# A change to a kernel

A Trainium2 kernel in raw Bass. Each change is traced through the code before it is run; then its result is given, and at the end why.

## The inputs

From the reference program:

~~~python
kernel_name = 'mk_gnn_resnorm_d1_gnn_r8_8d9e11'
_drawn_inputs = setup_inputs
def setup_inputs(seed: int=0):
    np.random.seed(seed)
    _w = jnp.asarray
    def _rec_inputs():
        import jax
        import jax.numpy as jnp
        _gk = jax.random.key(seed)
        x = -0.000202 + 1 * jax.random.normal(jax.random.fold_in(_gk, 1), (6250, 256), jnp.float32)
        src = jax.random.randint(jax.random.fold_in(_gk, 2), (200000,), 0, 6250, jnp.int32)
        dst = jax.random.randint(jax.random.fold_in(_gk, 3), (200000,), 0, 6250, jnp.int32)
        _o = jnp.argsort(dst, stable=True)
        src = src[_o]
        dst = dst[_o]
        return (x, src, dst)
    x, src, dst = _rec_inputs()
    def _L0_gnn_setup():
        import jax, jax.numpy as jnp
        import numpy as np
        N_NODES = 3125
        N_EDGES = 50000
        D = 256
        key = jax.random.key(seed)
        k1, k2, k3, k4, k5 = jax.random.split(key, 5)
        feat = jax.random.normal(k1, (N_NODES, D), dtype=jnp.float32)
        src = jax.random.randint(k2, (N_EDGES,), 0, N_NODES, dtype=jnp.int32)
        dst = jax.random.randint(k3, (N_EDGES,), 0, N_NODES, dtype=jnp.int32)
        a = float(np.sqrt(6.0 / (D + D)))
        W1 = jax.random.uniform(k4, (D, D), minval=-a, maxval=a, dtype=jnp.float32)
        W2 = jax.random.uniform(k5, (D, D), minval=-a, maxval=a, dtype=jnp.float32)
        b = jnp.zeros((D,), dtype=jnp.float32)
        return {'feat': feat, 'W1': W1, 'W2': W2, 'b': b, 'src': src, 'dst': dst}
    _L0_gnn_all = _L0_gnn_setup()
    _L0_gnn_in = {k: v for k, v in _L0_gnn_all.items() if k in ('W1', 'W2', 'b')}
    del _L0_gnn_all
    return {'x': x, 'src': src, 'dst': dst, 'L0_gnn_W1': _L0_gnn_in['W1'], 'L0_gnn_W2': _L0_gnn_in['W2'], 'L0_gnn_b': _L0_gnn_in['b']}
def setup_inputs(seed=0):
    import zlib
    import numpy as np
    out = dict(_drawn_inputs(seed))
    spreads = {'L0_gnn_b': (0.0, 0.8)}
    factors = {'L0_gnn_W2': 5.306}
    for name, (base, spread) in spreads.items():
        noise = np.random.default_rng([zlib.crc32(name.encode()), seed]).standard_normal(out[name].shape)
        drawn = base * np.exp(spread * noise) if base else spread * noise
        out[name] = jnp.asarray(drawn.astype(out[name].dtype))
    for name, factor in factors.items():
        out[name] = (out[name] * factor).astype(out[name].dtype)
    return out
~~~

## The kernel

This version passes the check below. Parts that the changes do not touch are left out, as marked.

~~~python
from contextlib import ExitStack
import concourse.bass as bass
from concourse import mybir
F32 = mybir.dt.float32
F32R = mybir.dt.float32r
BF16 = mybir.dt.bfloat16
I32 = mybir.dt.int32
F16 = mybir.dt.float16
ALU = mybir.AluOpType
ACT = mybir.ActivationFunctionType
AX_X = mybir.AxisListType.X
P = 128
TILES = 8
UNIT = 2
RING = 7
QUARTERS = 4
W = 48
NEAR = 3
LAG = 2
GATHER_BLOCKS = 16
# ... lines 21 to 27 left out
HALVES = 2
# ... lines 29 to 32 left out
HT = 16
# ... lines 34 to 41 left out
KEYS_AT = 22
TURN_STEP = 2
LAST_SOONER = 3
HOT_WINDOWS = 2
HOT_RING = 3
PAIR_RING = 4
# ... lines 48 to 54 stand in the diff
    BLOCKS = -(-N // P)
    BG = GATHER_BLOCKS
    BD = BLOCKS - BG
    ROWS_LAST = N - (BLOCKS - 1) * P
    HIST_GROUPS = -(-E // (P * HT))
    GROUPS = BG * QUARTERS + 1
    TT = HIST_GROUPS * HT
    GT = -(-(GROUPS + 1) // QUARTERS) * QUARTERS * TILES
    WN = LISTS_W * LIST_N
    WT = LISTS_W
    WB = P // WN
    HT2 = HOT_WINDOWS * WT
    BATCHES = BD * WB // HOT_WINDOWS
    LISTS_B = WB * WT
    SETS = -(-BLOCKS * LISTS_B // P)
    GSETS = BG * LISTS_B // P
    DSETS = SETS - GSETS
    ND0 = BG * P
# ... lines 73 to 75 left out
    assert BG * LISTS_B % P == 0 and TAB >= BD * LISTS_B and LKEYS % 2 == 0 and LKEYS <= P
    assert WB % HOT_WINDOWS == 0 and TILES % UNIT == 0
    ROW_CHUNKS = starts.shape[1]
# ... lines 79 to 81 left out
    assert SET_N & (SET_N - 1) == 0
    assert src_t.shape == (P, TT) and GT * P <= E
    y_dram = nc.dram_tensor("y_parts", [BLOCKS * P, PARTS * D], BF16, kind="Internal").ap()
    ctx = ExitStack()
    with ctx:
        def sb(name, shape, dt):
            return ctx.enter_context(nc.sbuf_tensor(name, shape, dt))
        def sem(name):
            return ctx.enter_context(nc.semaphore(name))
        ident = sb("ident", [P, P], F32)
# ... lines 92 to 98 left out
        w1_sb = sb("w1_sb", [P, H, D], F32)
        w2_sb = sb("w2_sb", [P, H, D], F32)
# ... lines 101 to 107 left out
        rs = sb("rs", [P, BLOCKS], F32)
# ... lines 109 to 130 left out
        def sbt(name, shape, dt):
            return tables.enter_context(nc.sbuf_tensor(name, shape, dt))
# ... lines 133 to 148 left out
        yp = sb("yp", [P, BLOCKS, HALVES * D], F32R)
# ... lines 150 to 158 left out
        STORED = [16 * sum(1 + (c >= CHUNKS - PARTED) for c in range(i, CHUNKS, STAGE)) for i in range(STAGE)]
        def pair_up(Q):
            nc.scalar.copy(pairs[:, Q % PAIR_RING, :, :, :],
                           tab[:, :, Q * HT2:(Q + 1) * HT2].unsqueeze(3).to_broadcast([P, 2, HT2, 2])
                           ).then_inc(s_pairs, 1)
        def place_hots(Q, k):
            cols, hots = ((LKEYS, key_hot), (P, lo_hot))[k]
            last = nc.vector.tensor_tensor(
                hots[:, Q % HOT_RING, :, :].rearrange("p t (c two) -> p t c two", two=2),
                iota_bps[:, 0:cols].rearrange("p (c two) -> p c two", two=2).unsqueeze(1)
                .to_broadcast([P, HT2, cols // 2, 2]),
                pairs[:, Q % PAIR_RING, k, :, :].unsqueeze(2).to_broadcast([P, HT2, cols // 2, 2]),
# ... lines 171 to 174 left out
        with ph1:
            def sb1(name, shape, dt):
# ... lines 177 to 229 left out
            with nc.Block() as block:
                @block.sync
                def _(sp):
                    sp.dma_start(starts_i[:, :], starts[:, :]).then_inc(s_starts, 16)
                    sp.dma_start(src_i[:, :], src_t[:, :]).then_inc(s_src, 16)
                    sp.dma_start(dst_f[:, :], dst_t[:, 0:GT]).then_inc(s_dst, 16)
                    sp.dma_start(xs[:, 0:BLOCKS - 1, :],
                                 x[0:(BLOCKS - 1) * P, :].rearrange("(c p) d -> p c d", p=P)).then_inc(s_x, 16)
                    sp.wait_ge(s_pad, 1)
                    sp.dma_start(xs[0:ROWS_LAST, BLOCKS - 1, :], x[(BLOCKS - 1) * P:N, :]).then_inc(s_x, 16)
                    sp.dma_start(w1_sb[:, :, :], w1.rearrange("(h p) d -> p h d", p=P)).then_inc(s_w, 16)
                    sp.dma_start(w2_sb[:, :, :], w2.rearrange("(h p) d -> p h d", p=P)).then_inc(s_w, 16)
# ... lines 242 to 247 left out
                    for c in range(CHUNKS - PARTED):
                        sp.wait_ge(s_p2, c + 1)
                        store(c, 0, PARTS * D)
                    for c in range(CHUNKS - PARTED, CHUNKS):
                        sp.wait_ge(s_p1, c + 1)
                        store(c, 0, 2 * D)
                    for c in range(CHUNKS - PARTED, CHUNKS):
                        sp.wait_ge(s_p2, c + 1)
                        store(c, 2 * D, PARTS * D)
                    sp.wait_ge(s_w, 48)
                @block.gpsimd
                def _(pool):
# ... lines 260 to 299 left out
                    for i, g in enumerate(pooled):
                        pool.wait_ge(s_pairs1, 2 * (sum(g * HT >= t1 for _, t1 in PAIR_PARTS) + 1))
# ... lines 302 to 310 left out
                def _(dve):
# ... lines 312 to 349 left out
                    def factor_hots(g):
                        part = sum(g * HT >= t1 for _, t1 in PAIR_PARTS)
                        dve.wait_ge(s_pairs1, 2 * (part + 1))
                        at = slice(g * HT, (g + 1) * HT)
# ... lines 354 to 385 left out
                    def list_keys():
# ... lines 387 to 392 left out
                        nc.vector.scalar_tensor_tensor(out=wkey[:, GSETS:, 1, :], in0=wkey[:, GSETS:, 1, :],
                                                       scalar=float(BLOCKS), in1=wbits[:, 1, :, :],
                                                       op0=ALU.mult, op1=ALU.add).then_inc(s_wkey, 1)
# ... lines 396 to 416 left out
                    nc.vector.tensor_tensor(rs[:, :], rs[:, :], rtmp[:, :], ALU.mult).then_inc(s_rs, 1)
# ... lines 418 to 452 left out
                def _(act):
# ... lines 454 to 463 left out
                    def steps(i):
# ... lines 465 to 470 left out
                        else:
# ... lines 472 to 474 left out
                            for t in range(HT):
                                last = nc.scalar.activation(hi_step[:, k % 2, t, :], iota_b[:, 0:HI_COLS], ACT.Sign,
                                                            bias=half_hi[:, g * HT + t:g * HT + t + 1])
                        last.then_inc(s_step, 1)
                    def list_table(b):
# ... lines 480 to 482 left out
                        nc.scalar.copy(into, wt_ps[:, b % 2, 0:m * P]).then_inc(s_wtc, 1)
                    def coverage():
                        act.wait_ge(s_tables, 1)
                        act.wait_ge(s_limits, 1)
                        nc.scalar.activation(minus_i[:, :], ident[:, :], ACT.Copy, scale=-1.0).then_inc(s_identr, 1)
                        nc.scalar.copy(ident_r[:, :], ident[:, :]).then_inc(s_identr, 1)
                        nc.scalar.activation(offset[:, :], rel[:, 0:GROUPS * TILES, 0], ACT.Square, bias=limits[:, 0:1]
                                             ).then_inc(s_square, 1)
                        nc.scalar.activation(side[:, :], dst_f[:, 0:GROUPS * TILES], ACT.Sign, scale=-1.0,
                                             bias=limits[:, 2:3], accum_out=met[:, 0:1]).then_inc(s_met, 1)
                        act.wait_ge(s_square, 1)
                        act.wait_ge(s_met, 1)
                        nc.scalar.activation(side[:, :], offset[:, :], ACT.Sign, scale=-1.0, bias=limits[:, 1:2],
                                             accum_out=met[:, 1:2]).then_inc(s_met, 1)
                    for i in range(len(stepped)):
                        if i == len(stepped) // 2:
                            coverage()
                        if i == kept_by[0] - 1:
                            act.wait_ge(s_lowbits, 1)
                            nc.scalar.copy(wkey[:, GSETS:, 0, :], wbits[:, 0, :, :]).then_inc(s_lowf, 1)
# ... lines 503 to 507 left out
                    nc.scalar.copy(step_sums[:, :], step_ps[0:LO_COLS, 0:2 * BLOCKS]).then_inc(s_stepsum, 1)
# ... lines 509 to 517 left out
                    def first_part(c):
# ... lines 519 to 522 left out
                        nc.scalar.copy(stage[:, c % STAGE, 0:b1 - b0, 0:D], yp[:, b0:b1, 0:D].bitcast(F32)
                                       ).then_inc(s_p0, 1)
                    def middle_part(c):
                        b0, b1 = X_CHUNKS[c]
                        act.wait_ge(s_r, c + 1)
                        nc.scalar.copy(stage[:, c % STAGE, 0:b1 - b0, D:2 * D], rest_ps[:, c % 2, 0:b1 - b0, :]
# ... lines 529 to 546 left out
                def _(pe):
                    pe.wait_ge(s_iota, 1)
                    for c in range(ROW_CHUNKS):
                        pe.wait_ge(s_below, sum(c >= c1 for _, c1 in BELOW_PARTS) + 1)
# ... lines 551 to 574 left out
                    def turn_lists(b):
# ... lines 576 to 582 left out
                        for i in range(m):
                            into = wt_ps[:, b % 2, i * P:(i + 1) * P]
                            if k == 1:
                                last = nc.tensor.transpose(into, wkey[:, s + i, 0, :], ident[:, :])
                            else:
                                nc.tensor.matmul(into, wkey[:, s + i, 1, :], ident[:, :] if s >= GSETS else ident_b[:, :],
                                                 start=True, stop=False)
                                last = nc.tensor.matmul(into, thr[:, s + i:s + i + 1].to_broadcast([P, P]), ident_b[:, :],
# ... lines 591 to 606 left out
                    def remainder(c):
                        b0, b1 = X_CHUNKS[c]
                        by_vector = sum(k <= c for k in FIRST_BY_VECTOR)
# ... lines 610 to 618 left out
                        for b in range(b0, b1, 2):
                            to = min(b + 2, b1)
                            into = rest_ps[:, c % 2, b - b0:to - b0, :]
                            for half in range(HALVES):
# ... lines 623 to 630 left out
        with ph2:
            def sb2(name, shape, dt):
                return ph2.enter_context(nc.sbuf_tensor(name, shape, dt))
            def ps2(name, shape, dt=F32):
                return ph2.enter_context(nc.psum_tensor(name, shape, dt))
            sb2("early_room", [P, PAIR_RING * 2 * HT2 * 2 + HOT_RING * HT2 * (P + LKEYS)], BF16)
            hot = sb2("hot", [P, 2, TILES, W], BF16)
# ... lines 638 to 650 stand in the diff
            stats = sb2("stats", [P, 2, 6], F32)
            mv = sb2("mv", [P, 2, 2], F32)
            veps = sb2("veps", [P, 2], F32)
            std = sb2("std", [P, 2], F32)
            rstd = sb2("rstd", [P, 2], F32)
            counts = sb2("counts", [P, 2, BLOCKS, P], F32R)
            y_rows = sb2("y_rows", [P, RING, UNIT, PARTS * D], BF16)
            gT = sb2("gT", [P, 2 * H, NEAR * P + W], F32)
            grp_ps = ps2("grp_ps", [P, 512])
            win_ps = ps2("win_ps", [P, 2, 512])
            g_ps = ps2("g_ps", [P, 2, 512])
            uvT_ps = ps2("uvT_ps", [P, 512])
            emb_ps = ps2("emb_ps", [P, 512])
            s_zero = sem("s_zero")
            s_rows = [sem(f"s_rows{q}") for q in range(RING)]
            s_hot = sem("s_hot")
            s_used = sem("s_used")
            s_acc = sem("s_acc")
# ... lines 669 to 685 stand in the diff
            DENSE = 1
            WINDOWS = BD * WB
            PRODUCTS = (BD + 1) * WB
            PIECES = 26
# ... lines 690 to 695 stand in the diff
                return slots[g]
            def last_group(j):
                return min(j * QUARTERS, GROUPS) - 1
# ... lines 699 to 714 stand in the diff
            acc_at = {group_slot(g) + ACC_AFTER: g for g in range(GROUPS)}
            ends = sorted([((d + 2) * WB, DENSE, d) for d in range(BD)] + [(gathered_from(b), 0, b) for b in range(BG)])
            assert all(b[0] - a[0] >= WB // 2 for a, b in zip(ends, ends[1:])) and ends[-1][0] + 16 < ALL
            ends[-1] = (ends[-1][0] - LAST_SOONER,) + ends[-1][1:]
            end_at = {at: n for n, (at, _, _) in enumerate(ends)}
            end_of = {(k, b): n for n, (_, k, b) in enumerate(ends)}
            def ends_due(u, after):
                return [end_at[u - after]] if u - after in end_at else []
            def node_block(n):
                _, k, b = ends[n]
                return b + BG if k == DENSE else b
            couples = sorted((end_of[k, b], k, tuple(range(b, min(b + 2, count))))
                             for k, count in ((0, BG), (DENSE, BD)) for b in range(0, count, 2))
            assert all(at >= i for i, (at, _, _) in enumerate(couples))
            TALLY = len(couples)
            FLAG = TALLY + 1
            def rows_in(n):
                return ROWS_LAST if node_block(n) == BLOCKS - 1 else P
            with nc.Block() as block:
                @block.sync
# ... lines 735 to 740 stand in the diff
                    for n in range(len(ends)):
                        at, m = node_block(n) * P, rows_in(n)
                        sp.wait_ge(s_o, n + 1)
                        sp.dma_start(out[at:at + m, :], emb[0:m, n % 2, :]).then_inc(s_out[n % 2], 16)
                        if n + 2 < len(ends):
                            load(n + 2)
                    for k in range(2):
                        sp.wait_ge(s_out[k], 16 * len(range(k, len(ends), 2)))
                @block.gpsimd
                def _(pool):
                    def gathers(k):
# ... lines 752 to 754 left out
                        for t in range(UNIT):
                            at = k * UNIT + t
                            nc.gpsimd.indirect_dma_start(
                                out=y_rows[:, k % RING, t, :], out_offset=None, in_=y_dram[:, :],
                                in_offset=bass.IndirectOffsetOnAxis(ap=idx_tab[:, at:at + 1], axis=0)
                            ).then_inc(s_rows[k % RING], 16)
                    nc.gpsimd.memset(gT[:, :, :], 0.0)
# ... lines 762 to 765 left out
                    for k in range(GROUPS * UNITS):
                        gathers(k)
                @block.scalar
                def _(act):
                    def keep_counts(u):
                        c, i = divmod(u, WB)
                        act.wait_ge(s_win, u + 1)
                        if i == 0 and c == 1:
                            for slot in range(STAGE):
                                act.wait_ge(s_ystore[slot], STORED[slot])
                        if i == 0 and c >= 2:
                            act.wait_ge(s_dense, c - 1)
# ... lines 778 to 810 stand in the diff
                    def row_std(n):
                        e = n % 2
                        act.wait_ge(s_var, n + 1)
                        nc.scalar.activation(std[:, e:e + 1], veps[:, e:e + 1], ACT.Sqrt).then_inc(s_std, 1)
                    for u in range(ALL):
                        if u % HOT_WINDOWS == 0 and u < WINDOWS:
                            for w in range(u, u + HOT_WINDOWS):
                                keep_counts(w)
                            Q = u // HOT_WINDOWS + PAIR_RING
# ... lines 820 to 833 stand in the diff
                            row_std(n)
                @block.tensor
                def _(pe):
                    def group(g):
# ... lines 838 to 846 stand in the diff
                            for h in range(H):
                                for t in range(UNIT):
                                    for m in range(PARTS):
                                        of = m * D + h * P
                                        last = nc.tensor.matmul(grp_ps[:, h * W:(h + 1) * W],
                                                                y_rows[:, k % RING, t, of:of + P],
# ... lines 853 to 857 left out
                    def window(u):
                        i, Q = u % WB, u // HOT_WINDOWS
                        if u % HOT_WINDOWS == 0:
# ... lines 861 to 863 left out
                        for t in range(WT):
                            of = (u % HOT_WINDOWS) * WT + t
                            last = nc.tensor.matmul(win_ps[:, i % 2, t * LKEYS:(t + 1) * LKEYS],
                                                    lo_hot[:, Q % HOT_RING, of, :],
                                                    key_hot[:, Q % HOT_RING, of, :], start=True, stop=True)
                        last.then_inc(s_win, 1)
                    def product(u):
                        c, i = u // WB - 1, u % WB
# ... lines 872 to 899 stand in the diff
                        if n >= 1:
                            pe.wait_ge(s_emb, n)
                        if n < TALLY:
                            pe.wait_ge(s_mask, n + 1)
                            for j, _ in enumerate(couples[n][2]):
                                for i, sign in enumerate((ones_b, minus_b)):
# ... lines 906 to 911 left out
                        for i, w in enumerate((w1_sb, w2_sb)):
                            for h in range(H):
                                last = nc.tensor.matmul(emb_ps[:, 0:D], uvT[:, i * H + h, :], w[:, h, :],
                                                        start=(i == 0 and h == 0), stop=(i == 1 and h == H - 1))
                        last.then_inc(s_prod, 1)
                    for u in range(ALL):
                        if u in group_at:
                            group(group_at[u])
                        if u % HOT_WINDOWS == 0 and u < WINDOWS:
                            for w in range(u, u + HOT_WINDOWS):
# ... lines 922 to 933 stand in the diff
                    def one_hots(g):
                        if g >= 2:
                            dve.wait_ge(s_used, (g - 1) * UNITS)
                        nc.vector.tensor_tensor(
                            hot[:, g % 2, :, :].rearrange("p t (c two) -> p t c two", two=2),
                            iota_ps[:, 0:W].rearrange("p (c two) -> p c two", two=2).unsqueeze(1)
                            .to_broadcast([P, TILES, W // 2, 2]),
                            rel[:, g * TILES:(g + 1) * TILES, :].unsqueeze(2).to_broadcast([P, TILES, W // 2, 2]),
                            ALU.is_equal).then_inc(s_hot, 1)
                    def accumulate(g):
# ... lines 944 to 947 left out
                        dve.wait_ge(s_used, (g + 1) * UNITS)
                        if g >= 1:
                            dve.wait_ge(s_acc, g)
                        if j >= 1:
                            dve.wait_ge(s_near, j)
                        at = gT[:, (j % 2) * H:(j % 2) * H + H, bass.ds(base, W)]
# ... lines 954 to 961 stand in the diff
                        nc.vector.tensor_copy(gT[:, new, 0:keep], gT[:, old, P:P + keep])
                        nc.vector.memset(gT[:, new, keep:], 0.0).then_inc(s_near, 1)
                    links = [0]
                    def link(ins):
                        links[0] += 1
                        ins.then_inc(s_v, 1)
# ... lines 968 to 994 stand in the diff
                        _, k, blocks = couples[n]
                        keys = tab[:, 0, :] if k == DENSE else tab_g
                        for j, b in enumerate(blocks):
                            last = nc.vector.tensor_tensor(
                                masks[:, j, :, :, :],
                                keys[:, b * LISTS_B:(b + 1) * LISTS_B].unsqueeze(1).unsqueeze(3)
                                .to_broadcast([P, 2, LISTS_B, LIST_N]),
                                steps_at[:, :, :].unsqueeze(2).to_broadcast([P, 2, LISTS_B, LIST_N]), ALU.is_ge)
                        last.then_inc(s_mask, 1)
                    def in_degrees(n):
                        if n < TALLY:
                            _, k, blocks = couples[n]
                            at = slice(blocks[0] + BG, blocks[-1] + BG + 1) if k == DENSE else slice(blocks[0], blocks[-1] + 1)
                            nc.vector.tensor_copy(degrees[:, at], emb_ps[:, D:D + len(blocks)])
                            link(nc.vector.tensor_scalar(has[:, at], emb_ps[:, D:D + len(blocks)], 0.0, None, ALU.is_gt))
                        if n == TALLY:
                            nc.vector.reduce_sum(tally[:, 0:1], degrees[:, :], axis=AX_X)
                            nc.vector.reduce_sum(tally[:, 1:2], degrees[:, BG:], axis=AX_X)
                            link(nc.vector.tensor_tensor(tally[:, 2:3], met[:, 0:1], met[:, 1:2], ALU.add))
                            link(nc.vector.scalar_tensor_tensor(out=tally[:, 2:3], in0=tally[:, 2:3], scalar=0.5,
                                                                in1=tally[:, 0:1], op0=ALU.mult, op1=ALU.add))
                            nc.vector.tensor_tensor(edges[:, :], tally[:, 2:3], tally[:, 1:2], ALU.add).then_inc(s_tally, 1)
                        if n == FLAG:
                            nc.vector.tensor_scalar(general[0:1, :], emb_ps[0:1, D:D + 1], reached[0:1, 0:1],
                                                    float(2 * E + GROUPS), ALU.add, ALU.not_equal).then_inc(s_flag, 1)
                    def embed(n):
                        e, at = n % 2, node_block(n)
                        dve.wait_ge(s_prod, n + 1)
# ... lines 1023 to 1025 left out
                        link(nc.vector.scalar_tensor_tensor(out=emb[:, e, :], in0=emb_ps[:, 0:D], scalar=has[:, at:at + 1],
                                                            in1=bias_sb[:, :], op0=ALU.mult, op1=ALU.add))
                        nc.vector.scalar_tensor_tensor(out=emb[:, e, :], in0=emb[:, e, :], scalar=0.01,
                                                       in1=emb[:, e, :], op0=ALU.mult, op1=ALU.max).then_inc(s_emb, 1)
                    def residual(n):
# ... lines 1031 to 1034 left out
                        link(nc.vector.scalar_tensor_tensor(out=emb[:, e, :], in0=emb[:, e, :], scalar=inv[:, e:e + 1],
                                                            in1=xb[:, e, :], op0=ALU.mult, op1=ALU.add))
                        link(nc.vector.bn_stats(stats[:, e, :], emb[:, e, :]))
                        nc.vector.nop(nofuse=True)
                        link(nc.vector.bn_aggr(mv[:, e, :], stats[:, e, :]))
                        nc.vector.tensor_scalar(veps[:, e:e + 1], mv[:, e, 1:2], 1e-5, None, ALU.add).then_inc(s_var, 1)
                    def layer_norm(n):
# ... lines 1042 to 1044 left out
                        nc.vector.tensor_scalar(emb[:, e, :], emb[:, e, :], mv[:, e, 0:1], rstd[:, e:e + 1],
                                                ALU.subtract, ALU.mult).then_inc(s_o, 1)
                    for u in range(ALL):
                        if u < WINDOWS and u // HOT_WINDOWS + 2 < BATCHES:
                            Q, k = u // HOT_WINDOWS + 2, u % HOT_WINDOWS
                            if k == 0 and u >= HOT_WINDOWS:
                                dve.wait_ge(s_win, u)
                            dve.wait_ge(s_pairs, Q + 1)
                            place_hots(Q, k)
                        if u in hot_at:
                            one_hots(hot_at[u])
                        for n in ends_due(u, SUMS_AFTER):
# ... lines 1057 to 1062 stand in the diff
                            if g % QUARTERS == 0:
                                move_on(g // QUARTERS)
                            if g == GROUPS:
                                move_on(BG + 1)
                        for n in ends_due(u, 10):
                            embed(n)
                        for n in ends_due(u, 13):
                            residual(n)
                        for n in ends_due(u, 16):
# ... lines 1072 to 1074 left out
        with ph3:
            def sb3(name, shape, dt):
                return ph3.enter_context(nc.sbuf_tensor(name, shape, dt))
            def ps3(name, shape):
                return ph3.enter_context(nc.psum_tensor(name, shape, F32))
# ... lines 1080 to 1085 left out
            assert PASSES * SPAN == BLOCKS
# ... lines 1087 to 1098 left out
            p_uvT = sb3("p_uvT", [P, 2 * H, P], F32)
# ... lines 1100 to 1137 left out
            with nc.Block() as block:
                @block.sync
                def _(sp):
                    with when_general(nc.sync):
                        sp.wait_ge(q_pad, 1)
                        sp.dma_start(p_src[0:LISTS, :], src.rearrange("(q e) -> q e", e=EDGES)).then_inc(q_edges, 16)
                        sp.dma_start(p_dsti[0:LISTS, :], dst.rearrange("(q e) -> q e", e=EDGES)).then_inc(q_edges, 16)
                        sp.wait_ge(q_edges, 32)
                        def stores(p):
                            for i in range(SPAN):
                                at = p * (SPAN * P) + i * P
                                n = rows_of(p, i)
                                sp.dma_start(p_x[0:n, :], x[bass.ds(at, n), :]).then_inc(q_x, 16)
                                sp.wait_ge(q_out, p * SPAN + (i + 1))
                                sp.dma_start(out[bass.ds(at, n), :], p_out[0:n, :]).then_inc(q_done, 16)
                                sp.wait_ge(q_done, (p * SPAN + (i + 1)) * 16)
                                sp.sem_inc(q_stored, 1)
                        sp.sem_inc(q_stored, 1)
                        run_passes(nc.sync, stores)
                @block.gpsimd
                def _(pool):
                    with when_general(nc.gpsimd):
# ... lines 1160 to 1165 left out
                        def gathers(turn, n, slot, t):
# ... lines 1167 to 1170 left out
                            for k in range(BATCH):
                                nc.gpsimd.indirect_dma_start(
                                    out=p_rows[:, slot, k, :], out_offset=None, in_=y_dram[:, :],
                                    in_offset=bass.IndirectOffsetOnAxis(ap=p_rownum[:, slot, k:k + 1], axis=0)
                                ).then_inc(q_rows[slot], 16)
                        run_passes(nc.gpsimd, lambda p: run_batches(nc.gpsimd, p, gathers))
                @block.scalar
                def _(act):
                    with when_general(nc.scalar):
                        act.wait_ge(q_edges, 32)
                        def numbers(turn, n, slot, t):
                            act.wait_ge(q_batch, n + 1)
                            nc.scalar.copy(p_rownum[:, slot, :],
                                           p_src[:, bass.ds(t * (SLOTS * BATCH) + slot * BATCH, BATCH)]
                                           ).then_inc(q_num, 1)
                        def ends(p):
# ... lines 1187 to 1201 left out
                def _(pe):
                    with when_general(nc.tensor):
                        def batch(turn, n, slot, t):
                            pe.wait_ge(q_rows[slot], turn * (16 * BATCH) + 16 * BATCH)
                            pe.wait_ge(q_hot, n + 1)
                            for k in range(BATCH):
                                for i in range(SPAN):
                                    lhsT = p_hot[:, slot % 2, k, i * P:(i + 1) * P]
                                    for m in range(PARTS):
                                        nc.tensor.matmul(sum_ps[:, i, 0:D], lhsT, p_rows[:, slot, k, m * D:(m + 1) * D],
# ... lines 1212 to 1215 left out
                        def blocks(p):
# ... lines 1217 to 1225 left out
                            for i in range(SPAN):
                                n = p * SPAN + i
                                pe.wait_ge(q_uv, n + 1)
                                for a in range(2):
                                    for h in range(H):
                                        last = nc.tensor.transpose(turn_ps[:, (a * H + h) * P:(a * H + h + 1) * P],
                                                                   p_uv[:, a, h * P:(h + 1) * P], ident[:, :])
                                last.then_inc(q_turned, 1)
                                pe.wait_ge(q_uvT, n + 1)
                                for a, w in enumerate((w1_sb, w2_sb)):
                                    for h in range(H):
                                        last = nc.tensor.matmul(sum_ps[:, i, 0:D], p_uvT[:, a * H + h, :], w[:, h, :],
                                                                start=(a == 0 and h == 0), stop=(a == 1 and h == H - 1))
# ... lines 1239 to 1241 left out
                        run_passes(nc.tensor, blocks)
                @block.vector
                def _(dve):
                    with when_general(nc.vector):
                        def one_hots(turn, n, slot, t):
                            dve.wait_ge(q_batch, n + (SLOTS - 1))
                            for k in range(BATCH):
                                last = nc.vector.tensor_scalar(
                                    p_hot[:, slot % 2, k, :], p_iota[:, :],
                                    p_dst[:, bass.ds(t * (SLOTS * BATCH) + (slot * BATCH + k), 1)], None, ALU.is_equal)
                            last.then_inc(q_hot, 1)
                        def link(ins, n, at):
                            ins.then_inc(q_v, 1)
                            dve.wait_ge(q_v, n * LINKS3 + at)
                        def ends(p):
                            run_batches(nc.vector, p, one_hots)
                            dve.wait_ge(q_sums, p + 1)
                            for i in range(SPAN):
# ... lines 1260 to 1262 left out
                                for a, op in enumerate((ALU.add, ALU.mult)):
                                    last = nc.vector.scalar_tensor_tensor(
                                        out=p_uv[:, a, :], in0=sum_ps[:, i, 0:D], scalar=rs[:, bass.ds(n, 1)],
                                        in1=p_x[:, :], op0=ALU.mult, op1=op)
                                last.then_inc(q_uv, 1)
                                dve.wait_ge(q_prod, n + 1)
                                link(nc.vector.scalar_tensor_tensor(
                                    out=p_emb[:, :], in0=sum_ps[:, i, 0:D], scalar=p_has[:, :], in1=bias_sb[:, :],
                                    op0=ALU.mult, op1=ALU.add), n, 1)
                                nc.vector.scalar_tensor_tensor(
                                    out=p_emb[:, :], in0=p_emb[:, :], scalar=0.01, in1=p_emb[:, :],
                                    op0=ALU.mult, op1=ALU.max).then_inc(q_emb, 1)
# ... lines 1275 to 1277 left out
                                link(nc.vector.scalar_tensor_tensor(
                                    out=p_y[:, :], in0=p_emb[:, :], scalar=p_inv[:, :], in1=p_x[:, :],
                                    op0=ALU.mult, op1=ALU.add), n, 4)
# ... lines 1281 to 1283 left out
                                nc.vector.tensor_scalar(p_veps[:, :], p_mv[:, 1:2], 1e-5, None,
                                                        ALU.add).then_inc(q_var, 1)
# ... lines 1286 to 1288 left out
                                nc.vector.tensor_scalar(p_out[:, :], p_y[:, :], p_mv[:, 0:1], p_rstd[:, :],
                                                        ALU.subtract, ALU.mult).then_inc(q_out, 1)
# ... lines 1291 to 1301 left out
                        run_passes(nc.vector, ends)
_INS = ['x', 'src', 'dst', 'L0_gnn_W1', 'L0_gnn_W2', 'L0_gnn_b']
def kernel(**inputs):
    import numpy as _np
# ... lines 1306 to 1310 left out
    for name in _INS:
        a = _np.ascontiguousarray(inputs[name])
        arrays[f"in_{name}_dram"] = a
        args.append(nc.dram_tensor(f"in_{name}_dram", a.shape, _mybir.dt.from_np(a.dtype), kind="ExternalInput").ap())
    edges = {k: _np.asarray(inputs[k]) for k in ('src', 'dst')}
    E = edges['src'].shape[0]
    rows = -(-E // LIST_STEP)
    tiles = -(-E // (P * HT)) * HT
    padded = {k: _np.pad(v, (0, tiles * P - E), constant_values=PAD_ID) for k, v in edges.items()}
    cols = -(-rows // P)
    words = {'src': padded['src'], 'dst': padded['dst'].astype(_np.float32).view(_np.int32)}
# ... lines 1322 to 1330 stand in the diff
    shape = tuple(inputs['x'].shape)
    args.append(nc.dram_tensor("out_0_dram", shape, _mybir.dt.float32, kind="ExternalOutput").ap())
    build(nc, *args)
    r = _run(nc, [arrays], core_ids=[0])
    return r.results[0]["out_0_dram"]
~~~

## The check

Each version is built for the chip and then run in the instruction-level simulator with its race detector on. The run must end, and the outputs must be finite and agree with the reference within bounds. A version can fail by a data race, a semaphore race, a deadlock, NaN or inf, wrong values, a read of memory that it has not written, or a refusal by the build. The simulator fills memory that was never written with NaN and refuses most reads of bytes that still belong to an earlier tile.

## Change 1, to the kernel above

~~~diff
--- before.py
+++ after.py
@@ -48,7 +48,7 @@
 SPAN = 7
 BATCH = 4
 SLOTS = 8
-def build(nc, x, src, dst, w1, w2, bias, src_t, dst_t, starts, spans, out):
+def build(nc, x, src, dst, w1, w2, bias, src_t, dst_t, x_t, starts, spans, out):
     N, D = x.shape
     E = src.shape[0]
     H = D // P
@@ -638,13 +638,13 @@
             masks = sb2("masks", [P, 2, 2, LISTS_B, LIST_N], BF16)
             tally = sb2("tally", [P, 3], F32)
             edges = sb2("edges", [P, 1], F32)
-            gb = sb2("gb", [P, H, P], F32)
             xb = sb2("xb", [P, 2, D], F32)
-            low_sum = sb2("low_sum", [P, D], F32)
-            uv = sb2("uv", [P, 2, D], F32)
+            xT = sb2("xT", [P, 2, H, P], F32)
+            squares = sb2("squares", [P, D], BF16)
+            total = sb2("total", [P, D], F32)
+            totalT = total[:, :].rearrange("p (h n) -> p h n", n=P)
             uvT = sb2("uvT", [P, 2 * H, P], F32)
             emb = sb2("emb", [P, 2, D], F32)
-            squares = gb[:, 0, :].bitcast(BF16)
             ss = sb2("ss", [P, 2], F32)
             nrm = sb2("nrm", [P, 2], F32)
             inv = sb2("inv", [P, 2], F32)
@@ -669,17 +669,14 @@
             s_win = sem("s_win")
             s_cnt = sem("s_cnt")
             s_dense = sem("s_dense")
-            s_lowsum = sem("s_lowsum"); s_whole = sem("s_whole")
-            s_gb = sem("s_gb")
+            s_lowsum = sem("s_lowsum")
             s_near = sem("s_near")
-            s_g0 = sem("s_g0")
-            s_uv = sem("s_uv"); s_uvT = sem("s_uvT"); s_uvc = sem("s_uvc"); s_prod = sem("s_prod")
+            s_total = sem("s_total"); s_uvT = sem("s_uvT"); s_uvc = sem("s_uvc"); s_prod = sem("s_prod")
             s_emb = sem("s_emb"); s_sq = sem("s_sq"); s_norm = sem("s_norm"); s_v = sem("s_v")
             s_var = sem("s_var"); s_std = sem("s_std"); s_o = sem("s_o")
             s_mask = sem("s_mask"); s_tally = sem("s_tally"); s_flag = sem("s_flag")
             s_xb = [sem("s_xb0"), sem("s_xb1")]
             s_out = [sem("s_out0"), sem("s_out1")]
-            GAT = 192
             CW = H * W
             UNITS = TILES // UNIT
             SPLIT = [BLOCKS * i // WB for i in range(WB + 1)]
@@ -690,6 +687,8 @@
             ALL = PRODUCTS + PIECES
             ACC_AFTER = 3
             SUMS_AFTER = 4
+            FACTORS_AFTER = 6
+            WEIGHTS_AFTER = 8
             slots = [FIRST_SLOT + g * SLOTS_A_GROUP[0] // SLOTS_A_GROUP[1] for g in range(GROUPS)]
             slots = [slot + slot % HOT_WINDOWS for slot in slots]
             def group_slot(g):
@@ -699,16 +698,7 @@
             def gathered_from(b):
                 at = group_slot(last_group(b + LAG)) + ACC_AFTER
                 return at + (WB // 2 - at) % WB
-            for b in range(BG):
-                at = gathered_from(b)
-                for g in range(GROUPS):
-                    if at <= slots[g] < at + SUMS_AFTER + 2:
-                        slots[g] = at + SUMS_AFTER + 2
-                    if g >= 1:
-                        slots[g] = max(slots[g], slots[g - 1] + 2 * HOT_WINDOWS)
             assert all(b > a for a, b in zip(slots, slots[1:]))
-            gathered_at = [gathered_from(b) for b in range(BG)]
-            assert not any(at <= slot < at + SUMS_AFTER + 2 for at in gathered_at for slot in slots)
             assert not any(slot % HOT_WINDOWS for slot in slots)
             group_at = {group_slot(g): g for g in range(GROUPS)}
             hot_at = {(group_slot(g - 1) + 1 if g else 0): g for g in range(GROUPS)}
@@ -735,6 +725,8 @@
                 def _(sp):
                     def load(n):
                         at, m = node_block(n) * P, rows_in(n)
+                        sp.dma_start(xT[:, n % 2, :, :], x_t[at:at + P, :].rearrange("p (h n) -> p h n", n=P)
+                                     ).then_inc(s_xb[n % 2], 16)
                         sp.dma_start(xb[0:m, n % 2, :], x[at:at + m, :]).then_inc(s_xb[n % 2], 16)
                     load(0)
                     load(1)
@@ -778,33 +770,18 @@
                         nc.scalar.copy(counts[:, c % 2, :, i * WN:(i + 1) * WN],
                                        win_ps[:, i % 2, 0:KEYS].rearrange("p (d s) -> p s d", s=BLOCKS)
                                        ).then_inc(s_cnt, 1)
-                    def block_sums(b):
-                        j = b + LAG
-                        act.wait_ge(s_near, j)
-                        if b >= 1:
-                            act.wait_ge(s_g0, b)
-                        nc.scalar.copy(gb[:, :, :], gT[:, (j % 2) * H:(j % 2) * H + H, 0:P]).then_inc(s_gb, 1)
                     def low_sums(n):
                         _, _, b = ends[n]
                         at = node_block(n)
                         act.wait_ge(s_dense, b + 1)
-                        if b >= 1:
-                            act.wait_ge(s_whole, b)
-                        nc.scalar.activation(low_sum[:, :], g_ps[:, b % 2, D:HALVES * D], ACT.Copy,
+                        if n >= 1:
+                            act.wait_ge(s_uvc, n)
+                        nc.scalar.activation(total[:, :], g_ps[:, b % 2, D:HALVES * D], ACT.Copy,
                                              scale=rs[:, at:at + 1]).then_inc(s_lowsum, 1)
-                    def copy_uvT(n):
-                        act.wait_ge(s_uvT, n + 1)
-                        if n >= 1:
-                            act.wait_ge(s_prod, n)
-                        nc.scalar.copy(uvT[:, :, :], uvT_ps[:, :].rearrange("p (h n) -> p h n", n=P)
-                                       ).then_inc(s_uvc, 1)
                     def row_norm(n):
                         e = n % 2
                         act.wait_ge(s_emb, n + 1)
-                        read = sum(ends[end_of[0, b]][0] <= ends[n][0] + 10 for b in range(BG))
-                        if read:
-                            act.wait_ge(s_g0, read)
-                        nc.scalar.activation(squares, emb[:, e, :], ACT.Square, accum_out=ss[:, e:e + 1]
+                        nc.scalar.activation(squares[:, :], emb[:, e, :], ACT.Square, accum_out=ss[:, e:e + 1]
                                              ).then_inc(s_sq, 1)
                         act.wait_ge(s_sq, n + 1)
                         nc.scalar.activation(nrm[:, e:e + 1], ss[:, e:e + 1], ACT.Sqrt).then_inc(s_norm, 1)
@@ -820,14 +797,9 @@
                             if Q < BATCHES:
                                 act.wait_ge(s_lo, Q - PAIR_RING + 1)
                                 pair_up(Q)
-                        for n in ends_due(u, 0):
-                            if ends[n][1] != DENSE:
-                                block_sums(ends[n][2])
                         for n in ends_due(u, 1):
                             if ends[n][1] == DENSE:
                                 low_sums(n)
-                        for n in ends_due(u, 6):
-                            copy_uvT(n)
                         for n in ends_due(u, 10):
                             row_norm(n)
                         for n in ends_due(u, 13):
@@ -838,9 +810,6 @@
                         pe.wait_ge(s_hot, g + 1)
                         if g >= 1:
                             pe.wait_ge(s_acc, g)
-                        read = [end_of[0, b] for b in range(BG) if gathered_at[b] < slots[g]]
-                        if read:
-                            pe.wait_ge(s_uv, read[-1] + 1)
                         for q in range(UNITS):
                             k = g * UNITS + q
                             pe.wait_ge(s_rows[k % RING], (k // RING + 1) * (16 * UNIT))
@@ -872,28 +841,25 @@
                         if i == 0:
                             pe.wait_ge(s_cnt, (c + 1) * WB)
                             if c >= 2:
-                                pe.wait_ge(s_uv, end_of[DENSE, c - 2] + 1)
+                                pe.wait_ge(s_total, end_of[DENSE, c - 2] + 1)
                         for s in range(SPLIT[i], SPLIT[i + 1]):
                             last = nc.tensor.matmul(g_ps[:, c % 2, :], counts[:, c % 2, s, :], yp[:, s, :],
                                                     start=(s == 0), stop=(s == BLOCKS - 1))
                         if i == WB - 1:
                             last.then_inc(s_dense, 1)
-                    def turn_sums(b):
-                        pe.wait_ge(s_gb, b + 1)
-                        if b >= 1:
-                            pe.wait_ge(s_uv, end_of[0, b - 1] + 1)
-                        pe.wait_ge(s_acc, sum(slot <= gathered_at[b] for slot in slots))
-                        for h in range(H):
-                            last = nc.tensor.transpose(grp_ps[:, GAT + h * P:GAT + (h + 1) * P], gb[:, h, :], ident[:, :])
-                        last.then_inc(s_g0, 1)
-                    def turn_uv(n):
-                        pe.wait_ge(s_uv, n + 1)
+                    def turn_total(n):
+                        _, k, _ = ends[n]
                         if n >= 1:
                             pe.wait_ge(s_uvc, n)
-                        for i in range(2):
+                        if k == DENSE:
+                            pe.wait_ge(s_total, n + 1)
                             for h in range(H):
-                                last = nc.tensor.transpose(uvT_ps[:, (i * H + h) * P:(i * H + h + 1) * P],
-                                                           uv[:, i, h * P:(h + 1) * P], ident[:, :])
+                                last = nc.tensor.transpose(uvT_ps[:, h * P:(h + 1) * P], total[:, h * P:(h + 1) * P],
+                                                           ident[:, :])
+                        else:
+                            at = node_block(n)
+                            last = nc.tensor.matmul(uvT_ps[:, D:D + P], rs[:, at:at + 1].to_broadcast([P, P]),
+                                                    ident[:, :], start=True, stop=True)
                         last.then_inc(s_uvT, 1)
                     def weights(n):
                         pe.wait_ge(s_uvc, n + 1)
@@ -922,12 +888,9 @@
                                 window(w)
                         if WB <= u < PRODUCTS:
                             product(u)
-                        for n in ends_due(u, 1):
-                            if ends[n][1] != DENSE:
-                                turn_sums(ends[n][2])
-                        for n in ends_due(u, 5):
-                            turn_uv(n)
-                        for n in ends_due(u, 7):
+                        for n in ends_due(u, SUMS_AFTER + 1):
+                            turn_total(n)
+                        for n in ends_due(u, WEIGHTS_AFTER):
                             weights(n)
                 @block.vector
                 def _(dve):
@@ -954,8 +917,6 @@
                         nc.vector.tensor_tensor(at, at, grp_ps[:, 0:CW].rearrange("p (h w) -> p h w", h=H),
                                                 ALU.add).then_inc(s_acc, 1)
                     def move_on(j):
-                        if j > LAG + 1:
-                            dve.wait_ge(s_gb, j - 1 - LAG)
                         dve.wait_ge(s_acc, last_group(j) + 1)
                         keep = (NEAR - 1) * P + W
                         new, old = slice((j % 2) * H, (j % 2) * H + H), slice(((j + 1) % 2) * H, ((j + 1) % 2) * H + H)
@@ -968,27 +929,31 @@
                         dve.wait_ge(s_v, links[0])
                     def sums(n):
                         _, k, b = ends[n]
-                        e, at = n % 2, node_block(n)
+                        at = node_block(n)
                         if k == DENSE:
                             dve.wait_ge(s_lowsum, b + 1)
+                            nc.vector.scalar_tensor_tensor(out=total[:, :], in0=g_ps[:, b % 2, 0:D],
+                                                           scalar=rs[:, at:at + 1], in1=total[:, :],
+                                                           op0=ALU.mult, op1=ALU.add).then_inc(s_total, 1)
+                    def factors(n):
+                        _, k, b = ends[n]
+                        e = n % 2
+                        dve.wait_ge(s_uvT, n + 1)
+                        if k == DENSE:
+                            sumT = uvT_ps[:, 0:D].rearrange("p (h n) -> p h n", n=P)
                         else:
-                            dve.wait_ge(s_g0, b + 1)
-                        dve.wait_ge(s_xb[e], (n // 2 + 1) * 16)
+                            j = b + LAG
+                            dve.wait_ge(s_near, j)
+                            sumT = totalT
+                            nc.vector.tensor_tensor(sumT, gT[:, (j % 2) * H:(j % 2) * H + H, 0:P],
+                                                    uvT_ps[:, D:D + P].unsqueeze(1).to_broadcast([P, H, P]),
+                                                    ALU.mult).then_inc(s_total, 1)
+                            dve.wait_ge(s_total, n + 1)
+                        dve.wait_ge(s_xb[e], (n // 2 + 1) * 32)
                         if n >= 1:
-                            dve.wait_ge(s_uvT, n)
-                        if k == DENSE:
-                            nc.vector.scalar_tensor_tensor(out=uv[:, 1, :], in0=g_ps[:, b % 2, 0:D],
-                                                           scalar=rs[:, at:at + 1], in1=low_sum[:, :],
-                                                           op0=ALU.mult, op1=ALU.add).then_inc(s_whole, 1)
-                            dve.wait_ge(s_whole, b + 1)
-                            nc.vector.tensor_tensor(uv[:, 0, :], uv[:, 1, :], xb[:, e, :], ALU.add)
-                            nc.vector.tensor_tensor(uv[:, 1, :], uv[:, 1, :], xb[:, e, :], ALU.mult).then_inc(s_uv, 1)
-                        else:
-                            g_in = grp_ps[:, GAT:GAT + D]
-                            nc.vector.scalar_tensor_tensor(out=uv[:, 0, :], in0=g_in, scalar=rs[:, at:at + 1],
-                                                           in1=xb[:, e, :], op0=ALU.mult, op1=ALU.add)
-                            nc.vector.scalar_tensor_tensor(out=uv[:, 1, :], in0=g_in, scalar=rs[:, at:at + 1],
-                                                           in1=xb[:, e, :], op0=ALU.mult, op1=ALU.mult).then_inc(s_uv, 1)
+                            dve.wait_ge(s_prod, n)
+                        nc.vector.tensor_tensor(uvT[:, 0:H, :], sumT, xT[:, e, :, :], ALU.add)
+                        nc.vector.tensor_tensor(uvT[:, H:2 * H, :], sumT, xT[:, e, :, :], ALU.mult).then_inc(s_uvc, 1)
                     def list_masks(n):
                         if n >= 1:
                             dve.wait_ge(s_prod, n)
@@ -1057,6 +1022,8 @@
                             sums(n)
                             if n < TALLY:
                                 list_masks(n)
+                        for n in ends_due(u, FACTORS_AFTER):
+                            factors(n)
                         if u in acc_at:
                             accumulate(acc_at[u])
                             g = acc_at[u] + 1
@@ -1322,9 +1289,13 @@
     spans = _np.stack([_np.lib.stride_tricks.sliding_window_view(words[k], P)[:rows * LIST_STEP:LIST_STEP]
                        for k in ('src', 'dst')], axis=1).reshape(rows, 2 * P)
     starts = _np.pad(edges['dst'][::LIST_STEP], (0, cols * P - rows), constant_values=PAD_ID).reshape(P, cols)
+    x = _np.asarray(inputs['x'])
+    blocks = -(-x.shape[0] // P)
+    x_t = _np.pad(x, ((0, blocks * P - x.shape[0]), (0, 0))).reshape(blocks, P, -1, P).transpose(0, 3, 2, 1
+                                                                                     ).reshape(blocks * P, -1)
     for name, a in (('src_t', padded['src'].reshape(tiles, P).T),
                     ('dst_t', padded['dst'].reshape(tiles, P).T.astype(_np.float32)),
-                    ('starts', starts), ('spans', spans)):
+                    ('x_t', x_t), ('starts', starts), ('spans', spans)):
         a = _np.ascontiguousarray(a)
         arrays[f"in_{name}_dram"] = a
         args.append(nc.dram_tensor(f"in_{name}_dram", a.shape, _mybir.dt.from_np(a.dtype), kind="ExternalInput").ap())
~~~

### Trace

1. Hunks in order.
- `build` gains `x_t`.
- SBUF: `gb`, `low_sum`, `uv` go; `xT`, `squares`, `total` come.
- Semaphores: `s_whole`, `s_gb`, `s_g0`, `s_uv` go; `s_total` comes; `GAT` goes.
- `FACTORS_AFTER = 6` and `WEIGHTS_AFTER = 8` are added. The loop that moved group slots goes.
- SP `load` issues a second DMA, into `xT`, on `s_xb`.
- ACT: `block_sums` and `copy_uvT` go; `low_sums` writes `total`; `row_norm` loses its `s_g0` wait.
- PE: `group` loses its `s_uv` wait; `product` waits on `s_total`; `turn_sums` and `turn_uv` become `turn_total`.
- DVE: `move_on` loses its `s_gb` wait; `sums` shrinks; `factors` writes `uvT`.
- Host: `x_t` is built and passed.

2. Host layout. `reshape(blocks, P, -1, P).transpose(0, 3, 2, 1)` gives [block, p, h, n], so row b*128+p, column h*128+n holds x[b*128+n, h*128+p]. The DMA of rows `at:at+P`, viewed `p (h n) -> p h n`, fills xT[p, h, n]. N = 6250 gives 49 blocks, and the pad fills 22 rows with zero. Arguments arrive as src_t, dst_t, x_t, starts, spans, which is the signature's order.

3. Space per partition. Removed: 1024 + 1024 + 2048 = 4096 B. Added: `xT` 2048, `squares` 512, `total` 1024 = 3584 B. Later buffers move down by 512 B. Phase 1's stores may still be reading `stage` here, since ACT waits on `s_ystore` only at c == 1. Could a shifted buffer meet it? `counts[0]` only moves down. The position of `stage` relative to the early `memset` of `gT` stands in left-out lines, and no conflict follows from the printed ones.

4. `s_xb`. Each load adds 16 + 16, and `factors` waits for `(n // 2 + 1) * 32`: 32 for n=0 and 1, 64 for n=2. Can the next load fill the count early? `load(n + 2)` follows `sp.wait_ge(s_o, n + 1)`, and layer_norm(n) comes after factors(n) on DVE, which had consumed the full count. Overwriting xT[n%2] and xb[n%2] is covered by the same wait. The `xb` read in `residual` comes later on DVE than the 32-count wait.

5. Order of `s_total`. Dense n increments in `sums` at end+4, gathered n in `factors` at end+6. Gaps between ends are at least WB//2. The value of WB is not printed; a WN of 8 would give WB = 16 and gaps of 8. Then factors(n-1) is at end(n)-2, before sums(n) at +4. For the last end, moved 3 sooner, a gap of 5 puts factors(n-1) at +1, still before +4. So the count after n is n+1 and one engine makes every increment.

6. `total`, written by ACT, DVE and again DVE. `low_sums(n)` waits for `s_uvc` n, so factors(n-1) is complete. If n-1 was dense, factors(n-1) had waited for `s_uvT` n, after the PE transposes read `total`. If it was gathered, the `s_uvc` increment sits on its last reader. The dense update in `sums` waits for `s_lowsum`. Gathered `factors` writes `total` after `s_uvT` n+1, and `turn_total(n)` had waited for `s_uvc` n. Its own read-back is held by `dve.wait_ge(s_total, n + 1)`. The Trainium skill's vector engine page says the drain alone does not protect a same-engine read after write; this wait does.

7. `uvT_ps` bank. PE writes columns 0:256 or 256:384 after `s_uvc` n, and DVE reads after `s_uvT` n+1. The gathered multiply is complete before `s_total` lets the pair run. The engines therefore alternate on the bank.

8. Gathered arithmetic. The matmul has lhsT[k, m] = rs[k] broadcast and rhs = ident, so out[m, n] = rs[n]: one row factor per node column on all 128 partitions. `gT` is [feature, h, node], so the product matches the old transpose-then-scale. Both operands are F32 with K = M = N = 128. A zero-step stationary operand already appears for `thr`. Blocks 0 to 15 have no pad nodes, and `rs` was complete before phase 2, where ACT already uses it.

9. `uvT`. DVE writes after `s_prod` n, so weights(n-1) has read it. `weights(n)` waits for `s_uvc` n+1. The dense operands are PSUM plus SBUF; the gathered pair is SBUF at partition 0 for both.

10. The wait removed from `move_on`. It guarded `gT[j%2]` against the ACT copy. The reader is now DVE. Does factors(b) precede move_on(b+LAG+2) in the queue? For WB = 16, gathered_from(b) lies at most 15 slots after the last group of quarter b+LAG accumulates, so factors is at most 21 after. Two quarters are 8 groups; 65 groups across about 544 slots suggests near 8 each, so 64. The tail case is block 13 (j = 15, groups to 59) against move_on(17) after group 64: about 40 slots against 21. Later accumulations of quarter j go to `bass.ds(base, W)`; the line giving `base` is left out, but the old ACT copy read the same columns 0:128 while these ran.

11. Waits removed from `group` and `row_norm`. They protected GAT columns of `grp_ps` and `squares` inside `gb`. Nothing but `accumulate` now reads `grp_ps`, under `s_acc` g, and `squares` is ACT's own buffer. With `g_ps`, product(c) waits for `s_total` at end_of[DENSE, c-2]+1; that increment follows both the ACT half (`s_lowsum`) and the DVE half.

12. Cycles. For dense n: low_sums +1, sums +4, turn_total +5, factors +6, weights +8, embed +10, each after its producer. The last end is at 541 under WB = 16. ACT at 542 waits for the product at 543, after the windows are finished; PE reaches it without needing that ACT copy, since turn_total is at 546. With gap 5, weights(n-1) at +3 precedes factors(n) at +6. In `list_masks(n)` at +4, `s_prod` n is also met.

13. Build assertions. Without the slot adjustment, rounding to even still ascends if the ratio exceeds 2. The remaining question is whether gathered_from(14) and gathered_from(15), fed by groups 63 and 64, fall in different WB periods; `FIRST_SLOT` and `SLOTS_A_GROUP` are left out, so this stays open.

14. Weighing. No printed line yields a fault. The riskiest new access is the shared `total`, closed by `act.wait_ge(s_uvc, n)` and `dve.wait_ge(s_total, n + 1)`. The unseen slot constants and `stage` placement leave a small risk of a build refusal or a race. The forecast is that the version will pass.

Verdict before the run: it passes the check (chance of passing: 86 in 100).

### Result

The version passed the check. It also gave the right result on a Trainium2 chip.

## Why change 1 passed

A near version failed with a data race:

~~~text
PsumBankConflict: PSUM bank conflict (core 0): DVE READ(grp_ps) and the earlier Activation WRITE(grp_ps) both use PSUM bank 1, partitions 0-31, and nothing orders them: the earlier instruction is Activation instruction #382 and engine DVE is only synchronized with Activation instructions through #378.
Prior Instruction I-5743 : ACT Activation wait:S[s_emb]>=1 out=[dt.float32@grp_ps_set+256:[[512, 128], [1, 256]], dt.float32@ss_set:[[2, 128], [1, 1]]] in=[dt.float32@emb_set:[[512, 128], [1, 256]], 0, 1, 0] func=ActivationFunctionType.Square  update:S[s_sq]++1
[cut]
~~~

From that version to this one:

~~~diff
--- before.py
+++ after.py
@@ -641,5 +641,5 @@
             xb = sb2("xb", [P, 2, D], F32)
             xT = sb2("xT", [P, 2, H, P], F32)
-            low_sum = sb2("low_sum", [P, D], F32)
+            squares = sb2("squares", [P, D], BF16)
             total = sb2("total", [P, D], F32)
             totalT = total[:, :].rearrange("p (h n) -> p h n", n=P)
@@ -658,5 +658,4 @@
             gT = sb2("gT", [P, 2 * H, NEAR * P + W], F32)
             grp_ps = ps2("grp_ps", [P, 512])
-            squares = grp_ps[:, D:2 * D]
             win_ps = ps2("win_ps", [P, 2, 512])
             g_ps = ps2("g_ps", [P, 2, 512])
@@ -776,12 +775,12 @@
                         at = node_block(n)
                         act.wait_ge(s_dense, b + 1)
-                        if b >= 1:
-                            act.wait_ge(s_total, end_of[DENSE, b - 1] + 1)
-                        nc.scalar.activation(low_sum[:, :], g_ps[:, b % 2, D:HALVES * D], ACT.Copy,
+                        if n >= 1:
+                            act.wait_ge(s_uvc, n)
+                        nc.scalar.activation(total[:, :], g_ps[:, b % 2, D:HALVES * D], ACT.Copy,
                                              scale=rs[:, at:at + 1]).then_inc(s_lowsum, 1)
                     def row_norm(n):
                         e = n % 2
                         act.wait_ge(s_emb, n + 1)
-                        nc.scalar.activation(squares, emb[:, e, :], ACT.Square, accum_out=ss[:, e:e + 1]
+                        nc.scalar.activation(squares[:, :], emb[:, e, :], ACT.Square, accum_out=ss[:, e:e + 1]
                                              ).then_inc(s_sq, 1)
                         act.wait_ge(s_sq, n + 1)
@@ -935,5 +934,5 @@
                             dve.wait_ge(s_lowsum, b + 1)
                             nc.vector.scalar_tensor_tensor(out=total[:, :], in0=g_ps[:, b % 2, 0:D],
-                                                           scalar=rs[:, at:at + 1], in1=low_sum[:, :],
+                                                           scalar=rs[:, at:at + 1], in1=total[:, :],
                                                            op0=ALU.mult, op1=ALU.add).then_inc(s_total, 1)
                     def factors(n):
~~~

The change deletes `gb`, which held `squares` in the original kernel, so `row_norm` needs a new place for its output. Here that is `squares = sb2("squares", [P, D], BF16)`: SBUF bytes that only ScalarE writes and nothing later reads.

The near version had `squares = grp_ps[:, D:2 * D]`. `grp_ps` is 512 fp32 columns, exactly one 2 KiB bank. The message shows the Square activation, waiting on `S[s_emb]>=1`, writing `grp_ps_set+256` for 256 columns. The DVE read is not quoted. It is likely `accumulate`, whose `grp_ps[:, 0:CW]` takes columns 0 to 95 and is the only printed read of that tensor. The columns are disjoint, but the bank is shared. The printed lines of `accumulate` wait on `s_used`, `s_acc` and `s_near`, not on `s_sq`, and the message says DVE is synchronized with Activation only through #378, while the write is #382.

The deciding rule, in the message and on the Trainium skill's PSUM page, is that two engines on one bank and 32-partition quadrant must be ordered, whatever the columns. The page measures on trn2 that a colliding read mostly gets wrong data, while a write that collides only with a read lands intact. The near version's behaviour on a chip is not shown.

The other shared buffer, `total`, is held by `act.wait_ge(s_uvc, n)` in `low_sums`.

The trace in hindsight. The forecast was right. Step 11 decided it: `squares` is ACT's own buffer, and only `accumulate` reads `grp_ps`. It did not spell out that a place in PSUM would collide by bank. Step 6 covers `total`, and the chain it gives recounts correctly. Steps 5, 10 and 12 rest on a guessed WB of 16, and step 10 also on a guessed spacing of 8 slots a group. Step 12 also takes the last end to be the dense one, which the left-out slot constants do not let a reader confirm. Step 3 left the placement of `stage` open and did not follow the early `load(0)` and `load(1)` into the new `xT`. Step 13 left the spacing of `gathered_from(14)` and `gathered_from(15)` open. The pass settles both for this build: the assertions held, and the race detector found no conflict with `stage`.

To carry over. When a change deletes a buffer that another name aliased, check where that scratch output now lives. If it shares a PSUM bank and quadrant with another engine's tensor, disjoint columns do not help, and a semaphore must order the two accesses.
